# A change to a kernel

A Trainium2 kernel in raw Bass. Each change is traced through the code before it is run; then its result is given, and at the end why.

## The kernel

This version passes the check below. Parts that the changes do not touch are left out, as marked.

~~~python
# ... lines 1 to 10 stand in the diff
    B, C, IMG, _ = x.shape
    _, TXT, D = txt.shape
    PATCH = 16
    SIDE = IMG // PATCH
    NP = SIDE * SIDE
    NI = NP + 1
    T = NI + TXT
    PD = tok_w.shape[1]
    KT = PD // P
    KD = D // P
    E, _, H = w_1.shape
    KH = H // P
    GB = 4
    NG = B // GB
# ... lines 25 to 30 stand in the diff
            return ctx.enter_context(nc.sbuf_tensor(name, shape, dt))
        def sem(name):
# ... lines 33 to 88 stand in the diff
        iota_ready = sem("iota_ready")
        consts_ready = sem("consts_ready")
        tokw_in = sem("tokw_in")
        x_in = [sem(f"x_in{c}") for c in range(C)]
        w_in = sem("w_in")
        small_in = sem("small_in")
# ... lines 95 to 100 left out
        tok_mm = sem("tok_mm")
# ... lines 102 to 118 left out
        num_mm = sem("num_mm")
        fin_done = sem("fin_done")
        stats2_done = sem("stats2_done")
        rstd2_done = sem("rstd2_done")
        norm2_done = sem("norm2_done")
        y2T_mm = sem("y2T_mm")
        y2T_done = sem("y2T_done")
        router_mm = sem("router_mm")
        logit_done = sem("logit_done")
# ... lines 128 to 148 stand in the diff
        def _(sp):
            sp.dma_start(tok_w_rows[:], tok_w.rearrange("(m p) d -> p m d", p=P)).then_inc(tokw_in, 16)
            for c in range(C):
                for r in range(SIDE):
                    sp.dma_start(x_rows[r * B:(r + 1) * B, c].rearrange("b y w -> b (y w)"),
# ... lines 154 to 170 stand in the diff
            pool.memset(ident[:], 0.0).then_inc(ident_set, 1)
            pool.memset(causal_f[:], 1.0).then_inc(ident_set, 1)
            pool.wait_ge(ident_set, 2)
            pool.affine_select(out=ident[:], in_=ident[:], compare_op=ALU.not_equal, fill=1.0, base=0,
                               pattern=[[-1, P]], channel_multiplier=1).then_inc(ident_ready, 1)
            pool.affine_select(out=causal_f[:], in_=causal_f[:], compare_op=ALU.is_ge, fill=0.0, base=0,
                               pattern=[[1, T]], channel_multiplier=-1).then_inc(causal_ready, 1)
# ... lines 178 to 188 stand in the diff
                    b = s
                    pool.wait_ge(stats1_done, b + 1)
                    pool.tensor_scalar(rstd1[:, b:b + 1], mv1[:, b, 1:2], LN_EPS, None, ALU.add).then_inc(pool_step, 1)
                    steps += 1
                    pool.wait_ge(pool_step, steps)
                    pool.tensor_tensor(rstd1[:, b:b + 1], rstd1[:, b:b + 1], neg_half[:], ALU.pow).then_inc(rstd1_done, 1)
                if s >= 5 and (s - 5) % GB == 0 and g < NG:
                    pool.wait_ge(proj_done, 6 * g + 6)
                    pool.tensor_scalar(aT[:], aT[:], A_EPS, None, ALU.add).then_inc(a_done, 1)
                    pool.wait_ge(scan_done, g + 1)
                    pool.tensor_tensor(kT[:, g % 2], kT[:, g % 2], gT[:], ALU.mult).then_inc(wk_done, 1)
                if 0 <= s - 9 < B:
                    b = s - 9
                    pool.wait_ge(stats2_done, b + 1)
                    pool.tensor_scalar(rstd2[:, b:b + 1], mv2[:, b, 1:2], LN_EPS, None, ALU.add).then_inc(pool_step, 1)
# ... lines 204 to 209 stand in the diff
                tiles.append((512, tok_wT[:, 2 * n:2 * n + 2, :], None))
            for c in range(C):
                for half in range(2):
                    for w in range(2):
                        k = 2 * c + half
                        tiles.append((W3 * ROWS, patches[:, k, :, :, w * W3:(w + 1) * W3].rearrange("p b r w -> p w r b"), W3))
# ... lines 216 to 224 left out
        def _(act):
            act.dma_start(w_rows[:, 0], w_q.rearrange("(m p) d -> p m d", p=P)).then_inc(w_in, 16)
            act.dma_start(w_rows[:, 1], w_k.rearrange("(m p) d -> p m d", p=P)).then_inc(w_in, 16)
            act.dma_start(w_rows[:, 2], w_a.rearrange("(m p) d -> p m d", p=P)).then_inc(w_in, 16)
            act.dma_start(w_rows[:, 3], w_v.rearrange("(m p) d -> p m d", p=P)).then_inc(w_in, 16)
            act.dma_start(pos_rows[:], pos[0]).then_inc(rows_in, 16)
            act.dma_start(add_rows[1:NI, :], tok_b.rearrange("(a d) -> a d", a=1).to_broadcast([NP, D])).then_inc(rows_in, 16)
            act.dma_start(add_rows[0:1, :], cls_token[0]).then_inc(rows_in, 16)
# ... lines 233 to 256 stand in the diff
                    g, i = b // GB, b % GB
                    act.wait_ge(yT_mm, b + 1)
                    if g >= 2:
                        act.wait_ge(v_mm, GB * (g - 1))
                    nc.scalar.activation(xT[:, g % 2, :, i * T:(i + 1) * T],
                                         bank[1][:, 0:KD * T].rearrange("p (k t) -> p k t", k=KD),
                                         ACT.Copy).then_inc(xT_done, 1)
                    if i == GB - 1:
                        for j in range(6):
                            w, m = j // 2, j % 2
                            act.wait_ge(proj_mm, 6 * g + j + 1)
                            if j == 0 and g >= 2:
                                act.wait_ge(score_mm, GB * (g - 1))
                            if w == 2 and g >= 1:
                                act.wait_ge(scan_done, g)
                            dst = (qT[:, g % 2, m], kT[:, g % 2, m], aT[:, m])[w]
                            nc.scalar.activation(dst, bank[2 + j % 2][:, 0:GT], ACT.Sigmoid if w == 2 else ACT.Relu,
                                                 bias=bias_cols[:, w, m:m + 1]).then_inc(proj_done, 1)
# ... lines 275 to 296 stand in the diff
            def step(ins):
                ins.then_inc(dve_step, 1)
                steps[0] += 1
                dve.wait_ge(dve_step, steps[0])
            dve.wait_ge(rows_in, 48)
            step(nc.vector.tensor_tensor(pos_rows[:], pos_rows[:], add_rows[:], ALU.add))
            dve.wait_ge(causal_ready, 1)
            nc.vector.tensor_copy(causal[:], causal_f[:]).then_inc(dve_step, 1)
            steps[0] += 1
            for c in range(C):
                dve.wait_ge(x_in[c], 16 * SIDE)
                nc.vector.tensor_copy(x_cols[:, c].rearrange("p w y x -> p y w x"),
                                      x_rows[:, c].rearrange("p y (w x) -> p y w x", x=PATCH)).then_inc(x_sorted, 1)
            for n, (width, dst, parts) in enumerate(setup_tiles()):
# ... lines 311 to 325 stand in the diff
                    nc.vector.tensor_tensor(h[0:NI, b, :], bank[0][0:NI, 0:D], pos_rows[:], ALU.add).then_inc(h0_done, 1)
                    dve.wait_ge(h0_done, b + 1)
                    ln_stats(b, mv1, stats1_done, 0)
# ... lines 329 to 360 left out
                if 0 <= s - 9 < B:
# ... lines 362 to 365 left out
                    nc.vector.scalar_tensor_tensor(out=h[:, b, :], in0=bank[6][0:T, 0:D], scalar=den[:, b % 2, 1:2],
                                                   in1=h[:, b, :], op0=ALU.mult, op1=ALU.add).then_inc(fin_done, 1)
                    dve.wait_ge(fin_done, b + 1)
                    ln_stats(b, mv2, stats2_done, 1)
                if 0 <= s - 10 < B:
                    b = s - 10
                    dve.wait_ge(rstd2_done, b + 1)
                    dve.wait_ge(stats2_done, b + 1)
                    if b >= 2:
                        dve.wait_ge(y2T_mm, b - 1)
                    nc.vector.tensor_scalar(y2[:, b % 2], h[:, b, :], mv2[:, b, 0:1], rstd2[:, b:b + 1],
                                            ALU.subtract, ALU.mult).then_inc(norm2_done, 1)
# ... lines 378 to 417 stand in the diff
            def tile_free(n):
                if n >= 6:
                    m = n - 6
# ... lines 421 to 423 left out
            for t in range(3):
                tile_free(n)
                for k in range(2):
                    for m in range(KD):
                        ins = nc.tensor.transpose(bank[n % 6][:, (2 * k + m) * P:(2 * k + m + 1) * P],
# ... lines 429 to 455 left out
            for i in range(4):
                tile_free(n)
                for k in range(KD):
                    for m in range(KD):
                        ins = nc.tensor.transpose(bank[n % 6][:, (2 * k + m) * P:(2 * k + m + 1) * P],
                                                  w_rows[:, i, m, k * P:(k + 1) * P], ident[:])
                ins.then_inc(turned, 1)
                n += 1
# ... lines 464 to 477 stand in the diff
                if 0 <= s - 2 < B:
                    b = s - 2
                    g = b // GB
# ... lines 481 to 483 left out
                    for k in range(KD):
                        ins = nc.tensor.transpose(bank[1][:, k * T:(k + 1) * T], y[:, b % 2, k * P:(k + 1) * P], ident[0:T, 0:T])
# ... lines 486 to 504 left out
                if 0 <= s - 8 < B:
# ... lines 506 to 511 left out
                    for k in range(KD):
                        ins = nc.tensor.matmul(bank[5][0:T, 0:T], kT[:, g % 2, k, i * T:(i + 1) * T], qT[:, g % 2, k, i * T:(i + 1) * T],
                                               start=(k == 0), stop=(k == KD - 1))
                    ins.then_inc(score_mm, 1)
                if 0 <= s - 9 < B:
                    b = s - 9
                    pe.wait_ge(mask_done, b + 1)
# ... lines 519 to 524 stand in the diff
                    pe.wait_ge(norm2_done, b + 1)
                    if b:
                        pe.wait_ge(y2T_done, b)
                    for k in range(KD):
                        ins = nc.tensor.transpose(bank[7][:, k * T:(k + 1) * T], y2[:, b % 2, k * P:(k + 1) * P], ident[0:T, 0:T])
                    ins.then_inc(y2T_mm, 1)
                if 0 <= s - 12 < B:
# ... lines 532 to 579 stand in the diff
_OUTS = [((16, 114, 256), 'float32')]
def kernel(**inputs):
    import numpy as _np
    import concourse.bacc as _bacc
    from concourse import mybir as _mybir
    from concourse.bass_utils import run_bass_kernel_spmd as _run
# ... lines 586 to 591 left out
    for i, (shape, dtype) in enumerate(_OUTS):
# ... lines 593 to 597 left out
~~~

## The check

Each version is built for the chip and then run in the instruction-level simulator with its race detector on. The run must end, and the outputs must be finite and agree with the reference within bounds. A version can fail by a data race, a semaphore race, a deadlock, NaN or inf, wrong values, a read of memory that it has not written, or a refusal by the build. The simulator fills memory that was never written with NaN and refuses most reads of bytes that still belong to an earlier tile.

## Change 1, to the kernel above

~~~diff
--- before.py
+++ after.py
@@ -1,10 +1,14 @@
 from contextlib import ExitStack
+import numpy as np
 import concourse.bass as bass
 from concourse import mybir
 F32 = mybir.dt.float32
 U32 = mybir.dt.uint32
+BF16 = mybir.dt.bfloat16
+F32R = mybir.dt.float32r
 ALU = mybir.AluOpType
 ACT = mybir.ActivationFunctionType
+AX = mybir.AxisListType
 P = 128
 def fusion_block(nc, x, txt, tok_w, tok_b, cls_token, pos, w_q, b_q, w_k, b_k, w_v, b_v, w_a, b_a,
                  w_r, b_r, w_1, b_1, w_2, b_2, out):
@@ -25,6 +29,11 @@
     GT = GB * T
     ROWS = B * SIDE
     W3 = SIDE // 2
+    CAP = -(-B * T // P)
+    NBLK = E * CAP + 1
+    NT = (2 * B * T - E) // P + E
+    WCH = KD * H
+    NX = 6
     LN_EPS, A_EPS, DEN_EPS = 1e-5, 1e-6, 1e-6
     with ExitStack() as ctx:
         def sb(name, shape, dt=F32):
@@ -33,56 +42,81 @@
             return ctx.enter_context(nc.semaphore(name))
         bank = [ctx.enter_context(nc.psum_tensor(f"bank{i}", [P, 512], F32)) for i in range(8)]
         ident = sb("ident", [P, P])
-        causal = sb("causal", [P, T], U32)
-        causal_f = sb("causal_f", [P, T])
-        iota8 = sb("iota8", [P, E])
-        x_rows = sb("x_rows", [ROWS, C, PATCH, IMG])
-        x_cols = sb("x_cols", [ROWS, C, SIDE, PATCH, PATCH])
-        patches = sb("patches", [P, KT, B, SIDE, SIDE])
-        tok_w_rows = sb("tok_w_rows", [P, KD, PD])
-        tok_wT = sb("tok_wT", [P, KT, D])
-        w_rows = sb("w_rows", [P, 4, KD, D])
-        wT = sb("wT", [P, 4, KD, D])
+        h = sb("h", [T, B, D])
+        dest_f = sb("dest_f", [T, GB, 2])
+        dest = sb("dest", [T, B, 2], U32)
+        payload = sb("payload", [T, B, 2], U32)
+        top8 = sb("top8", [T, B, 8])
+        idx8 = sb("idx8", [T, GB, 8], U32)
+        idx_f = sb("idx_f", [T, GB, 2])
+        gap = sb("gap", [T, B])
+        gate2 = sb("gate2", [T, 2, B])
+        iota8 = sb("iota8", [T, E])
+        region0 = sb("region0", [T, E])
+        before = sb("before", [T, T], BF16)
+        ones_b = sb("ones_b", [T, T], BF16)
+        picked = sb("picked", [T, 2, GB, E])
+        picked_b = sb("picked_b", [T, B, E], BF16)
+        slot_of = sb("slot_of", [T, GB, E])
+        logit = sb("logit", [T, GB, E])
+        tile_no = sb("tile_no", [NT, 1])
+        steps_of = sb("steps_of", [NT, CAP])
+        counts = sb("counts", [NT, E])
+        over = sb("over", [NT, E, CAP])
+        ntiles = sb("ntiles", [NT, E])
+        upto = sb("upto", [NT, E])
+        passed = sb("passed", [NT, 2, E])
+        of_tile = sb("of_tile", [NT, 3])
+        block_u = sb("block_u", [NT, 1], U32)
+        expert_row = sb("expert_row", [1, NT], U32)
+        ids_u = sb("ids_u", [NT, P], U32)
+        ids_f = sb("ids_f", [NT, P])
+        id_col = sb("id_col", [P, NT])
+        wrap = sb("wrap", [P, NT])
+        put_idx = sb("put_idx", [P, NT], U32)
+        get_idx = sb("get_idx", [P, NT], U32)
+        b1_all = sb("b1_all", [P, E, H])
+        b2_all = sb("b2_all", [P, E, D])
+        raw = sb("raw", [P, 2, WCH])
+        gathered = sb("gathered", [P, NX, D])
         bias_cols = sb("bias_cols", [P, 3, KD])
-        bv_all = sb("bv_all", [T, D])
         br_all = sb("br_all", [T, E])
         wr = sb("wr", [P, KD, E])
-        pos_rows = sb("pos_rows", [NI, D])
-        add_rows = sb("add_rows", [NI, D])
-        tokT = sb("tokT", [P, KD, B, NI])
-        h = sb("h", [T, B, D])
         stats = sb("stats", [T, 2, 6])
         mv1 = sb("mv1", [T, B, 2])
         mv2 = sb("mv2", [T, B, 2])
         rstd1 = sb("rstd1", [T, B])
         rstd2 = sb("rstd2", [T, B])
         neg_half = sb("neg_half", [T, 1])
-        y = sb("y", [T, 2, D])
-        y2 = sb("y2", [T, 2, D])
-        xT = sb("xT", [P, 2, KD, GT])
-        qT = sb("qT", [P, 2, KD, GT])
-        kT = sb("kT", [P, 2, KD, GT])
-        aT = sb("aT", [P, KD, GT])
-        gT = sb("gT", [P, KD, GT])
-        zeros = sb("zeros", [P, T])
-        v = sb("v", [T, 2 * GB, D + 1])
-        sT = sb("sT", [T, 2, T])
         den = sb("den", [T, 2, 2])
-        y2T = sb("y2T", [P, KD, B * T])
-        top8 = sb("top8", [T, B, 8])
-        idx8 = sb("idx8", [T, B, 8], U32)
-        logit = sb("logit", [T, 2, E])
-        idx_f = sb("idx_f", [T, B, 2])
-        gap = sb("gap", [T, B])
-        gate2 = sb("gate2", [T, 2, B])
-        onehot = sb("onehot", [T, 2, B, E])
-        gates = sb("gates", [T, B, E])
-        gatesT = sb("gatesT", [E, 2, T])
-        b2_rows = sb("b2_rows", [E, D])
-        b1_cols = sb("b1_cols", [P, E, KH])
-        w1s = sb("w1s", [P, 2, KD, H])
-        w2s = sb("w2s", [P, 2, KH, D])
-        hT = sb("hT", [P, 2, KH, GT])
+        def size(tensors):
+            return sum(mybir.dt.size(dt) * int(np.prod(shape[1:])) for _, shape, dt in tensors)
+        def shared(firsts, thens):
+            assert size(firsts) <= size(thens), (size(firsts), size(thens))
+            with ExitStack() as inner:
+                first = [inner.enter_context(nc.sbuf_tensor(*t)) for t in firsts]
+            return first, [ctx.enter_context(nc.sbuf_tensor(*t)) for t in thens]
+        tokens_only = [("w_rows", [P, 4, KD, D], F32), ("add_rows", [NI, D], F32), ("y", [T, 2, D], F32), ("y2", [T, 2, D], F32),
+                       ("zero_rows", [P, D], F32), ("empty_ids", [NBLK, P], U32), ("causal", [P, T], U32),
+                       ("causal_f", [P, T], F32), ("bv_all", [T, D], F32), ("pos_rows", [NI, D], F32)]
+        experts_only = [("xT_hi", [P, 2, KD, P], F32R), ("xT_lo", [P, 2, KD, P], F32R), ("h_rows", [P, 2, H], F32),
+                        ("hT_hi", [P, 2, KH, P], F32R), ("hT_lo", [P, 2, KH, P], F32R), ("y_rows", [P, 2, D], F32)]
+        (w_rows, add_rows, y, y2, zero_rows, empty_ids, causal, causal_f, bv_all, pos_rows), \
+            (xT_hi, xT_lo, h_rows, hT_hi, hT_lo, y_rows) = shared(tokens_only, experts_only)
+        weights = [("weights", [P, E, 2, 2, WCH], F32R)]
+        patches_only = [("x_rows", [ROWS, C, PATCH, IMG], F32), ("x_cols", [ROWS, C, SIDE, PATCH, PATCH], F32),
+                        ("patches", [P, KT, B, SIDE, SIDE], F32), ("tok_w_rows", [P, KD, PD], F32), ("tok_wT", [P, KT, D], F32)]
+        gap_words = (size(weights) // 2 - size(patches_only)) // 4
+        attention_only = [("wT", [P, 4, KD, D], F32), ("xT", [P, 2, KD, GT], F32), ("qT", [P, 2, KD, GT], F32),
+                          ("kT", [P, 2, KD, GT], F32), ("aT", [P, KD, GT], F32), ("gT", [P, KD, GT], F32),
+                          ("v", [T, 2 * GB, D + 1], F32), ("tokT", [P, KD, B, NI], F32), ("y2T", [P, 2, KD, T], F32),
+                          ("sT", [T, 2, T], F32), ("zeros", [P, T], F32)]
+        (x_rows, x_cols, patches, tok_w_rows, tok_wT, _, wT, xT, qT, kT, aT, gT, v, tokT, y2T, sT, zeros), (w_all,) = shared(
+            patches_only + [("between", [P, gap_words], F32)] + attention_only, weights)
+        back = gathered[0:T, 0:4, :].rearrange("t (i k) d -> t i k d", i=2)
+        x_tok = nc.dram_tensor("x_tok", [B * T + P, D], F32).ap()
+        slot_ids = nc.dram_tensor("slot_ids", [NBLK * P, 1], U32).ap()
+        y_tok = nc.dram_tensor("y_tok", [2 * B * T + P, D], F32).ap()
         ident_set = sem("ident_set")
         ident_ready = sem("ident_ready")
         causal_ready = sem("causal_ready")
@@ -128,21 +162,48 @@
         top_done = sem("top_done")
         gap_done = sem("gap_done")
         gate_sig = sem("gate_sig")
-        gates_done = sem("gates_done")
-        gT_mm = sem("gT_mm")
-        gT_done = sem("gT_done")
-        b2_mm = sem("b2_mm")
-        b2_added = sem("b2_added")
         dve_step = sem("dve_step")
         pool_step = sem("pool_step")
-        w1_in = [sem(f"w1_in{i}") for i in range(2)]
-        w2_in = [sem(f"w2_in{i}") for i in range(2)]
+        zeroed = sem("zeroed")
+        empty_in = sem("empty_in")
+        x_tok_put = sem("x_tok_put")
+        bias_in = sem("bias_in")
+        picked_done = sem("picked_done")
+        rank_mm = sem("rank_mm")
+        slot_read = sem("slot_read")
+        dest_done = sem("dest_done")
+        ids_put = sem("ids_put")
+        count_mm = sem("count_mm")
+        block_done = sem("block_done")
+        expert_mm = sem("expert_mm")
+        expert_done = sem("expert_done")
+        ids_in = sem("ids_in")
+        ids_f_done = sem("ids_f_done")
+        ids_mm = sem("ids_mm")
+        idx_done = sem("idx_done")
+        raw_in = [sem(f"raw_in{i}") for i in range(2)]
+        hi_done = sem("hi_done")
+        lo_done = sem("lo_done")
+        got = [sem(f"got{i}") for i in range(2)]
+        put = [sem(f"put{i}") for i in range(2)]
+        tx_mm = sem("tx_mm")
+        xhi_done = sem("xhi_done")
+        xlo_done = sem("xlo_done")
         up_mm = sem("up_mm")
-        up_done = sem("up_done")
+        h_done = sem("h_done")
+        th_mm = sem("th_mm")
+        hhi_done = sem("hhi_done")
+        hlo_done = sem("hlo_done")
         down_mm = sem("down_mm")
-        down_done = sem("down_done")
+        y_done = sem("y_done")
+        back_in = [sem(f"back_in{i}") for i in range(4)]
+        mixed = sem("mixed")
         stored = sem("stored")
-        SLOTS = B + 12
+        SLOTS = B + 13
+        NCH = 2 * E
+        EARLY = NCH // 2
+        def w_part(n, part):
+            return w_all[:, n // 2, part, n % 2, :]
         NSETUP = 3 + C * 2 * 2 + 4
         block = ctx.enter_context(nc.Block())
         @block.sync
@@ -154,17 +215,41 @@
                                  x[:, c, r * PATCH:(r + 1) * PATCH, :].rearrange("b y w -> b (y w)")).then_inc(x_in[c], 16)
             for b in range(B):
                 sp.dma_start(h[NI:T, b, :], txt[b]).then_inc(txt_in, 16)
-            def load_expert(e):
-                sp.dma_start(w1s[:, e % 2], w_1[e].rearrange("(k p) n -> p k n", p=P)).then_inc(w1_in[e % 2], 16)
-                sp.dma_start(w2s[:, e % 2], w_2[e].rearrange("(k p) n -> p k n", p=P)).then_inc(w2_in[e % 2], 16)
-            load_expert(0)
-            load_expert(1)
-            for e in range(2, E):
-                sp.wait_ge(down_mm, (e - 1) * B)
-                load_expert(e)
+            sp.wait_ge(zeroed, 2)
+            sp.dma_start(x_tok[B * T:B * T + P], zero_rows[:]).then_inc(empty_in, 16)
+            sp.dma_start(slot_ids.rearrange("(n p) a -> n (p a)", p=P), empty_ids[:]).then_inc(empty_in, 16)
+            sp.dma_start(b1_all[:], b_1.rearrange("(a e) n -> a e n", a=1).to_broadcast([P, E, H])).then_inc(bias_in, 16)
+            sp.dma_start(b2_all[:], b_2.rearrange("(a e) n -> a e n", a=1).to_broadcast([P, E, D])).then_inc(bias_in, 16)
+            def load_matrix(n):
+                if n >= 2:
+                    sp.wait_ge(lo_done, n - 1)
+                m, w = (w_1, w_2)[n % 2], n // 2
+                sp.dma_start(raw[:, n % 2].rearrange("p (k n) -> p k n", k=(KD, KH)[n % 2]),
+                             m[w].rearrange("(k p) n -> p k n", p=P)).then_inc(raw_in[n % 2], 16)
+            load_matrix(0)
+            load_matrix(1)
+            n = 2
             for b in range(B):
-                sp.wait_ge(down_done, (E - 1) * B + b + 1)
-                sp.dma_start(out[b], h[:, b, :]).then_inc(stored, 16)
+                sp.wait_ge(norm2_done, b + 1)
+                sp.dma_start(x_tok[b * T:(b + 1) * T], y2[:, b % 2]).then_inc(x_tok_put, 16)
+                if n < EARLY and b >= 1:
+                    load_matrix(n)
+                    n += 1
+            while n < NCH:
+                load_matrix(n)
+                n += 1
+            for i in range(2):
+                sp.wait_ge(put[i], 16 * (NT // 2))
+            for b in range(B):
+                if b >= 2:
+                    sp.wait_ge(mixed, b - 1)
+                for k in range(2):
+                    sp.dma_start(back[:, b % 2, k], y_tok[(k * B + b) * T:(k * B + b + 1) * T]).then_inc(back_in[2 * (b % 2) + k], 16)
+                if b:
+                    sp.wait_ge(mixed, b)
+                    sp.dma_start(out[b - 1], h[:, b - 1, :]).then_inc(stored, 16)
+            sp.wait_ge(mixed, B)
+            sp.dma_start(out[B - 1], h[:, B - 1, :]).then_inc(stored, 16)
             sp.wait_ge(stored, 16 * B)
         @block.gpsimd
         def _(pool):
@@ -178,11 +263,41 @@
             pool.iota(iota8[:], pattern=[[1, E]], base=0, channel_multiplier=0,
                       allow_small_or_imprecise_dtypes=True).then_inc(iota_ready, 1)
             pool.memset(neg_half[:], -0.5).then_inc(pool_step, 1)
+            pool.memset(zero_rows[:], 0.0).then_inc(zeroed, 1)
+            pool.iota(empty_ids[:], pattern=[[1, P]], base=2 * B * T, channel_multiplier=0).then_inc(zeroed, 1)
             pool.memset(zeros[:], 0.0).then_inc(consts_ready, 1)
             pool.memset(v[:, :, D:D + 1], 1.0).then_inc(consts_ready, 1)
             pool.memset(sT[:], 0.0).then_inc(consts_ready, 1)
             pool.memset(tokT[:, :, :, 0:1], 0.0).then_inc(consts_ready, 1)
-            steps = 1
+            pool.iota(payload[:], pattern=[[T, B], [B * T, 2]], base=0, channel_multiplier=1).then_inc(consts_ready, 1)
+            pool.iota(region0[:], pattern=[[CAP * P, E]], base=0, channel_multiplier=0,
+                      allow_small_or_imprecise_dtypes=True).then_inc(consts_ready, 1)
+            pool.iota(tile_no[:], pattern=[[1, 1]], base=0, channel_multiplier=1,
+                      allow_small_or_imprecise_dtypes=True).then_inc(consts_ready, 1)
+            pool.iota(steps_of[:], pattern=[[P, CAP]], base=0, channel_multiplier=0,
+                      allow_small_or_imprecise_dtypes=True).then_inc(consts_ready, 1)
+            pool.memset(ones_b[:], 1.0).then_inc(consts_ready, 1)
+            pool.memset(before[:], 1.0).then_inc(pool_step, 1)
+            pool.wait_ge(pool_step, 2)
+            pool.affine_select(out=before[:], in_=before[:], compare_op=ALU.is_gt, fill=0.0, base=0,
+                               pattern=[[1, T]], channel_multiplier=-1).then_inc(consts_ready, 1)
+            steps = 2
+            def split(n, with_hi):
+                pool.wait_ge(raw_in[n % 2], 16 * (n // 2 + 1))
+                if with_hi:
+                    pool.tensor_copy(w_part(n, 0), raw[:, n % 2]).then_inc(hi_done, 1)
+                pool.wait_ge(hi_done, n + 1)
+                if n:
+                    pool.wait_ge(lo_done, n)
+                pool.tensor_tensor(w_part(n, 1), raw[:, n % 2], w_part(n, 0).bitcast(F32), ALU.subtract).then_inc(lo_done, 1)
+            def put_ids(g):
+                if g == 0:
+                    pool.wait_ge(empty_in, 32)
+                pool.wait_ge(dest_done, g + 1)
+                for b in range(g * GB, (g + 1) * GB):
+                    for k in range(2):
+                        pool.indirect_dma_start(out=slot_ids, out_offset=bass.IndirectOffsetOnAxis(ap=dest[:, b, k:k + 1], axis=0),
+                                                in_=payload[:, b, k:k + 1], in_offset=None).then_inc(ids_put, 16)
             for s in range(SLOTS):
                 g = (s - 5) // GB
                 if s < B:
@@ -204,6 +319,33 @@
                     steps += 1
                     pool.wait_ge(pool_step, steps)
                     pool.tensor_tensor(rstd2[:, b:b + 1], rstd2[:, b:b + 1], neg_half[:], ALU.pow).then_inc(rstd2_done, 1)
+                if s >= 16 and (s - 16) % GB == 0 and (s - 16) // GB < NG:
+                    put_ids((s - 16) // GB)
+                if 9 <= s < 9 + EARLY:
+                    pool.wait_ge(tok_mm, 4)
+                    split(s - 9, True)
+            pool.wait_ge(ids_put, 16 * 2 * B)
+            pool.wait_ge(block_done, 1)
+            pool.indirect_dma_start(out=ids_u[:], out_offset=None, in_=slot_ids.rearrange("(n p) a -> n (p a)", p=P),
+                                    in_offset=bass.IndirectOffsetOnAxis(ap=block_u[:], axis=0)).then_inc(ids_in, 16)
+            def gather(i):
+                if i >= 2:
+                    pool.wait_ge(got[i % 2], 16 * (i // 2))
+                if i >= NX:
+                    pool.wait_ge(tx_mm, i - NX + 1)
+                pool.indirect_dma_start(out=gathered[:, i % NX, :], out_offset=None, in_=x_tok,
+                                        in_offset=bass.IndirectOffsetOnAxis(ap=get_idx[:, i:i + 1], axis=0)).then_inc(got[i % 2], 16)
+            pool.wait_ge(idx_done, 1)
+            pool.wait_ge(x_tok_put, 16 * B)
+            pool.wait_ge(empty_in, 32)
+            for i in range(NX):
+                gather(i)
+            for i in range(NT):
+                pool.wait_ge(y_done, i + 1)
+                pool.indirect_dma_start(out=y_tok, out_offset=bass.IndirectOffsetOnAxis(ap=put_idx[:, i:i + 1], axis=0),
+                                        in_=y_rows[:, i % 2], in_offset=None).then_inc(put[i % 2], 16)
+                if i + NX < NT:
+                    gather(i + NX)
         def setup_tiles():
             tiles = []
             for n in range(3):
@@ -233,24 +375,22 @@
             with nc.allow_non_contiguous_dma(reason="biases"):
                 for i, bias in enumerate((b_q, b_k, b_a)):
                     act.dma_start(bias_cols[:, i, :], bias.rearrange("(m p) -> p m", p=P)).then_inc(small_in, 16)
-                act.dma_start(b1_cols[:], b_1.rearrange("e (m p) -> p e m", p=P)).then_inc(small_in, 16)
             act.dma_start(bv_all[:], b_v.rearrange("(a d) -> a d", a=1).to_broadcast([T, D])).then_inc(small_in, 16)
             act.dma_start(br_all[:], b_r.rearrange("(a d) -> a d", a=1).to_broadcast([T, E])).then_inc(small_in, 16)
             act.dma_start(wr[:], w_r.rearrange("(k p) e -> p k e", p=P)).then_inc(small_in, 16)
-            act.dma_start(b2_rows[:], b_2).then_inc(small_in, 16)
             for n, (width, dst, parts) in enumerate(setup_tiles()):
                 if n % 2 == 0:
                     act.wait_ge(turned, n + 1)
                     nc.scalar.activation(dst, tile_view(n, width, parts), ACT.Copy).then_inc(moved_act, 1)
                 if n == 2 + 12:
-                    act.wait_ge(consts_ready, 4)
+                    act.wait_ge(consts_ready, 10)
                     for j in range(4):
                         m, half = j // 2, j % 2
                         act.wait_ge(tok_mm, j + 1)
                         nc.scalar.activation(tokT[:, m, half * 8:half * 8 + 8, 1:NI],
                                              bank[6 + j % 2][:, 0:8 * NP].rearrange("p (b n) -> p b n", b=8),
                                              ACT.Copy).then_inc(tok_moved, 1)
-            act.wait_ge(small_in, 16 * 8)
+            act.wait_ge(small_in, 16 * 6)
             for s in range(SLOTS):
                 if 0 <= s - 2 < B:
                     b = s - 2
@@ -275,22 +415,42 @@
                 if 0 <= s - 11 < B:
                     b = s - 11
                     act.wait_ge(y2T_mm, b + 1)
-                    nc.scalar.activation(y2T[:, :, b * T:(b + 1) * T],
+                    if b >= 2:
+                        act.wait_ge(router_mm, b - 1)
+                    nc.scalar.activation(y2T[:, b % 2],
                                          bank[7][:, 0:KD * T].rearrange("p (k t) -> p k t", k=KD),
                                          ACT.Copy).then_inc(y2T_done, 1)
             act.wait_ge(gap_done, 1)
             nc.scalar.activation(gate2[:, 0], gap[:], ACT.Sigmoid).then_inc(gate_sig, 1)
             nc.scalar.activation(gate2[:, 1], gap[:], ACT.Sigmoid, scale=-1.0).then_inc(gate_sig, 1)
-            for e in range(E):
-                for g in range(NG):
-                    u = e * NG + g
-                    for m in range(KH):
-                        n = u * KH + m
-                        act.wait_ge(up_mm, n + 1)
-                        if u >= 2:
-                            act.wait_ge(down_mm, (u - 1) * GB)
-                        nc.scalar.activation(hT[:, u % 2, m], bank[2 + m % 2][:, 0:GT], ACT.Relu,
-                                             bias=b1_cols[:, e, m:m + 1]).then_inc(up_done, 1)
+            for n in range(EARLY, NCH):
+                if n == EARLY:
+                    act.wait_ge(router_mm, B)
+                    act.wait_ge(num_mm, B)
+                act.wait_ge(raw_in[n % 2], 16 * (n // 2 + 1))
+                nc.scalar.activation(w_part(n, 0), raw[:, n % 2], ACT.Copy).then_inc(hi_done, 1)
+            def high_x(i, par, first=False):
+                act.wait_ge(tx_mm, i + 1)
+                if not first:
+                    act.wait_ge(up_mm, i - 1)
+                nc.scalar.activation(xT_hi[:, par], bank[par][:, 0:D].rearrange("p (k t) -> p k t", k=KD), ACT.Copy).then_inc(xhi_done, 1)
+            def high_h(i, par, first=False):
+                act.wait_ge(th_mm, i + 1)
+                if not first:
+                    act.wait_ge(down_mm, i - 1)
+                nc.scalar.activation(hT_hi[:, par], bank[4 + par][:, :].rearrange("p (k t) -> p k t", k=KH), ACT.Relu).then_inc(hhi_done, 1)
+            high_x(0, 0, True)
+            high_x(1, 1, True)
+            high_h(0, 0, True)
+            high_x(2, 0)
+            high_h(1, 1, True)
+            high_x(3, 1)
+            with act.Fori(2, NT - 2, 2) as i:
+                for u in range(2):
+                    high_h(i + u, u)
+                    high_x(i + u + 2, u)
+            high_h(NT - 2, 0)
+            high_h(NT - 1, 1)
         @block.vector
         def _(dve):
             steps = [0]
@@ -311,15 +471,42 @@
                 if n % 2 == 1:
                     dve.wait_ge(turned, n + 1)
                     nc.vector.tensor_copy(dst, tile_view(n, width, parts)).then_inc(moved_dve, 1)
-            dve.wait_ge(small_in, 16 * 8)
+            dve.wait_ge(small_in, 16 * 6)
             dve.wait_ge(iota_ready, 1)
-            dve.wait_ge(consts_ready, 4)
+            dve.wait_ge(consts_ready, 10)
             dve.wait_ge(dve_step, steps[0])
             dve.wait_ge(txt_in, 16 * B)
             def ln_stats(b, mv, done, j):
                 step(nc.vector.bn_stats(stats[:, j], h[:, b, :]))
                 nc.vector.bn_aggr(mv[:, b, :], stats[:, j]).then_inc(done, 1)
-            for s in range(SLOTS + 1):
+            def choose(g):
+                bs = slice(g * GB, (g + 1) * GB)
+                nc.vector.tensor_tensor(logit[:], bank[0][0:T, 256:256 + GB * E].rearrange("t (b e) -> t b e", b=GB),
+                                        br_all[:].rearrange("t (a e) -> t a e", a=1).to_broadcast([T, GB, E]), ALU.add).then_inc(logit_done, 1)
+                dve.wait_ge(logit_done, g + 1)
+                for i in range(GB):
+                    ins = nc.vector.max(top8[:, g * GB + i], logit[:, i])
+                step(ins)
+                for i in range(GB):
+                    ins = nc.vector.max_index(idx8[:, i], top8[:, g * GB + i], logit[:, i])
+                step(ins)
+                step(nc.vector.tensor_copy(idx_f[:], idx8[:, :, 0:2]))
+                for k in range(2):
+                    ins = nc.vector.tensor_tensor(picked[:, k], iota8[:].rearrange("t (a e) -> t a e", a=1).to_broadcast([T, GB, E]),
+                                                  idx_f[:, :, k:k + 1].to_broadcast([T, GB, E]), ALU.is_equal)
+                step(ins)
+                nc.vector.tensor_tensor(picked_b[:, bs], picked[:, 0], picked[:, 1], ALU.add).then_inc(picked_done, 1)
+            def place(g):
+                dve.wait_ge(rank_mm, g + 1)
+                nc.vector.tensor_tensor(slot_of[:], bank[6][0:T, 320:320 + GB * E].rearrange("t (b e) -> t b e", b=GB),
+                                        region0[:].rearrange("t (a e) -> t a e", a=1).to_broadcast([T, GB, E]), ALU.add).then_inc(slot_read, 1)
+                dve.wait_ge(slot_read, g + 1)
+                for k in range(2):
+                    ins = nc.vector.tensor_tensor(picked[:, k], picked[:, k], slot_of[:], ALU.mult)
+                step(ins)
+                step(nc.vector.tensor_reduce(dest_f[:].rearrange("t b k -> t k b"), picked[:], AX.X, ALU.add))
+                nc.vector.tensor_copy(dest[:, g * GB:(g + 1) * GB], dest_f[:]).then_inc(dest_done, 1)
+            for s in range(SLOTS):
                 if s < B:
                     b = s
                     dve.wait_ge(tokens_mm, b + 1)
@@ -378,40 +565,97 @@
                 if 0 <= s - 12 < B:
                     b = s - 12
                     dve.wait_ge(router_mm, b + 1)
-                    nc.vector.tensor_tensor(logit[:, b % 2], bank[0][0:T, 256:256 + E], br_all[:], ALU.add).then_inc(logit_done, 1)
-                    dve.wait_ge(logit_done, b + 1)
-                    step(nc.vector.max(top8[:, b], logit[:, b % 2]))
-                    nc.vector.max_index(idx8[:, b], top8[:, b], logit[:, b % 2]).then_inc(top_done, 1)
-            dve.wait_ge(top_done, B)
+                    if b % GB == GB - 1:
+                        choose(b // GB)
+                if s >= 16 and (s - 16) % GB == 0 and (s - 16) // GB < NG:
+                    place((s - 16) // GB)
+            dve.wait_ge(count_mm, 1)
+            step(nc.vector.tensor_copy(counts[:], bank[5][0:NT, 0:E]))
+            step(nc.vector.tensor_tensor(over[:], counts[:].rearrange("i (e a) -> i e a", a=1).to_broadcast([NT, E, CAP]),
+                                         steps_of[:].rearrange("i (a j) -> i a j", a=1).to_broadcast([NT, E, CAP]), ALU.is_gt))
+            step(nc.vector.tensor_reduce(ntiles[:], over[:], AX.X, ALU.add))
+            step(nc.vector.tensor_tensor_scan(upto[:], ntiles[:], zeros[0:NT, 0:E], 0.0, ALU.add, ALU.add))
+            step(nc.vector.tensor_scalar(passed[:, 0], upto[:], tile_no[:], None, ALU.is_le))
+            step(nc.vector.tensor_tensor(passed[:, 1], passed[:, 0], ntiles[:], ALU.mult))
+            step(nc.vector.tensor_reduce(of_tile[:, 0:2], passed[:], AX.X, ALU.add))
+            step(nc.vector.tensor_scalar(of_tile[:, 2:3], of_tile[:, 0:1], float(CAP), tile_no[:], ALU.mult, ALU.add))
+            nc.vector.tensor_scalar(block_u[:], of_tile[:, 2:3], of_tile[:, 1:2], float(NBLK - 1), ALU.subtract, ALU.min).then_inc(block_done, 1)
             nc.vector.tensor_tensor(gap[:], top8[:, :, 0], top8[:, :, 1], ALU.subtract).then_inc(gap_done, 1)
-            step(nc.vector.tensor_copy(idx_f[:], idx8[:, :, 0:2]))
-            for j in range(2):
-                ins = nc.vector.tensor_tensor(onehot[:, j], iota8[0:T, :].rearrange("t (a e) -> t a e", a=1).to_broadcast([T, B, E]),
-                                              idx_f[:, :, j:j + 1].to_broadcast([T, B, E]), ALU.is_equal)
-            step(ins)
+            dve.wait_ge(expert_mm, 1)
+            nc.vector.tensor_scalar(expert_row[:], bank[4][0:1, 0:NT], float(E - 1), None, ALU.min).then_inc(expert_done, 1)
+            dve.wait_ge(ids_in, 16)
+            nc.vector.tensor_copy(ids_f[:], ids_u[:]).then_inc(ids_f_done, 1)
+            dve.wait_ge(ids_mm, 1)
+            step(nc.vector.tensor_copy(id_col[:], bank[6][:, 0:NT]))
+            nc.vector.tensor_copy(put_idx[:], id_col[:])
+            step(nc.vector.tensor_scalar(wrap[:], id_col[:], float(B * T), -float(B * T), ALU.is_ge, ALU.mult))
+            nc.vector.tensor_tensor(get_idx[:], id_col[:], wrap[:], ALU.add).then_inc(idx_done, 1)
+            for n in range(EARLY, NCH):
+                dve.wait_ge(hi_done, n + 1)
+                nc.vector.tensor_tensor(w_part(n, 1), raw[:, n % 2], w_part(n, 0).bitcast(F32), ALU.subtract).then_inc(lo_done, 1)
+            dve.wait_ge(bias_in, 32)
+            dve.wait_ge(empty_in, 32)
+            dve.wait_ge(x_tok_put, 16 * B)
+            dve.wait_ge(expert_done, 1)
+            def low_x(i, par):
+                dve.wait_ge(xhi_done, i + 1)
+                nc.vector.tensor_tensor(xT_lo[:, par], bank[par][:, 0:D].rearrange("p (k t) -> p k t", k=KD),
+                                        xT_hi[:, par].bitcast(F32), ALU.subtract).then_inc(xlo_done, 1)
+            def hidden(i, par, e, first=False):
+                dve.wait_ge(up_mm, i + 1)
+                if not first:
+                    dve.wait_ge(th_mm, i - 1)
+                nc.vector.tensor_tensor(h_rows[:, par], bank[2 + par][:, :], b1_all[:, e, :], ALU.add).then_inc(h_done, 1)
+            def low_h(i, par):
+                dve.wait_ge(hhi_done, i + 1)
+                nc.vector.scalar_tensor_tensor(out=hT_lo[:, par], in0=bank[4 + par][:, :].rearrange("p (k t) -> p k t", k=KH), scalar=0.0,
+                                               in1=hT_hi[:, par].bitcast(F32), op0=ALU.max, op1=ALU.subtract).then_inc(hlo_done, 1)
+            def result(i, par, e, first=False, halves=None):
+                dve.wait_ge(down_mm, i + 1)
+                if not first:
+                    dve.wait_ge(put[par], halves)
+                nc.vector.tensor_tensor(y_rows[:, par], bank[6 + par][:, 0:D], b2_all[:, e, :], ALU.add).then_inc(y_done, 1)
+            def expert(i):
+                return dve.value_load(expert_row[0:1, bass.ds(i, 1)], min_val=0, max_val=E - 1)
+            low_x(0, 0)
+            hidden(0, 0, expert(0), True)
+            low_x(1, 1)
+            low_h(0, 0)
+            hidden(1, 1, expert(1), True)
+            low_x(2, 0)
+            low_h(1, 1)
+            hidden(2, 0, expert(2))
+            low_x(3, 1)
+            result(0, 0, expert(0), True)
+            low_h(2, 0)
+            hidden(3, 1, expert(3))
+            low_x(4, 0)
+            result(1, 1, expert(1), True)
+            with dve.Fori(3, NT - 3, 2) as i:
+                for u in range(2):
+                    par = (1 + u) % 2
+                    low_h(i + u, par)
+                    hidden(i + u + 1, 1 - par, expert(i + u + 1))
+                    low_x(i + u + 2, par)
+                    result(i + u - 1, 1 - par, expert(i + u - 1), halves=(i - 1) * 8)
+            for i in range(NT - 3, NT):
+                low_h(i, i % 2)
+                if i + 1 < NT:
+                    hidden(i + 1, (i + 1) % 2, expert(i + 1))
+                if i + 2 < NT:
+                    low_x(i + 2, i % 2)
+                result(i - 1, (i - 1) % 2, expert(i - 1), halves=16 * ((i - 1) // 2))
+            result(NT - 1, (NT - 1) % 2, expert(NT - 1), halves=16 * ((NT - 1) // 2))
             dve.wait_ge(gate_sig, 2)
-            for j in range(2):
-                ins = nc.vector.tensor_tensor(onehot[:, j], onehot[:, j],
-                                              gate2[:, j].rearrange("t (b a) -> t b a", a=1).to_broadcast([T, B, E]), ALU.mult)
-            step(ins)
-            nc.vector.tensor_tensor(gates[:], onehot[:, 0], onehot[:, 1], ALU.add).then_inc(gates_done, 1)
-            dve.wait_ge(gates_done, 1)
             for b in range(B):
-                dve.wait_ge(gT_mm, b + 1)
-                if b >= 2:
-                    dve.wait_ge(b2_mm, b - 1)
-                nc.vector.tensor_copy(gatesT[:, b % 2], bank[0][0:E, 0:T]).then_inc(gT_done, 1)
-                dve.wait_ge(b2_mm, b + 1)
-                nc.vector.tensor_tensor(h[:, b, :], bank[1][0:T, 0:D], h[:, b, :], ALU.add).then_inc(b2_added, 1)
-            dve.wait_ge(b2_added, B)
-            for e in range(E):
-                for b in range(B):
-                    n = e * B + b
-                    dve.wait_ge(down_mm, n + 1)
-                    if e:
-                        dve.wait_ge(down_done, n - B + 1)
-                    nc.vector.scalar_tensor_tensor(out=h[:, b, :], in0=bank[4 + n % 4][0:T, 0:D], scalar=gates[:, b, e:e + 1],
-                                                   in1=h[:, b, :], op0=ALU.mult, op1=ALU.add).then_inc(down_done, 1)
+                for k in range(2):
+                    dve.wait_ge(back_in[2 * (b % 2) + k], 16 * (b // 2 + 1))
+                    ins = nc.vector.scalar_tensor_tensor(out=h[:, b, :], in0=back[:, b % 2, k], scalar=gate2[:, k, b:b + 1],
+                                                         in1=h[:, b, :], op0=ALU.mult, op1=ALU.add)
+                    if k == 0:
+                        step(ins)
+                    else:
+                        ins.then_inc(mixed, 1)
         @block.tensor
         def _(pe):
             pe.wait_ge(ident_ready, 1)
@@ -464,14 +708,12 @@
             pe.wait_ge(moved_act, (NSETUP + 1) // 2)
             pe.wait_ge(moved_dve, NSETUP // 2)
             pe.wait_ge(tok_moved, 4)
-            pe.wait_ge(small_in, 16 * 8)
-            for s in range(SLOTS + 1):
+            pe.wait_ge(small_in, 16 * 6)
+            for s in range(SLOTS):
                 if s < B:
                     b = s
                     if b:
                         pe.wait_ge(h0_done, b)
-                    if b > 12:
-                        pe.wait_ge(logit_done, b - 12)
                     for m in range(KD):
                         ins = nc.tensor.transpose(bank[0][0:NI, m * P:(m + 1) * P], tokT[:, m, b, :], ident[:])
                     ins.then_inc(tokens_mm, 1)
@@ -519,6 +761,8 @@
                     pe.wait_ge(v_done, b + 1)
                     if b:
                         pe.wait_ge(fin_done, b)
+                    if s > 16:
+                        pe.wait_ge(slot_read, (s - 17) // GB + 1)
                     nc.tensor.matmul(bank[6][0:T, 0:D + 1], sT[:, b % 2], v[:, b % (2 * GB), :], start=True, stop=True).then_inc(num_mm, 1)
                 if 0 <= s - 11 < B:
                     b = s - 11
@@ -532,48 +776,83 @@
                     b = s - 12
                     pe.wait_ge(y2T_done, b + 1)
                     pe.wait_ge(h0_done, min(B, b + 13))
-                    if b:
-                        pe.wait_ge(logit_done, b)
+                    if b >= GB:
+                        pe.wait_ge(logit_done, b // GB)
+                    col = 256 + (b % GB) * E
                     for k in range(KD):
-                        ins = nc.tensor.matmul(bank[0][0:T, 256:256 + E], y2T[:, k, b * T:(b + 1) * T], wr[:, k, :],
+                        ins = nc.tensor.matmul(bank[0][0:T, col:col + E], y2T[:, b % 2, k, :], wr[:, k, :],
                                                start=(k == 0), stop=(k == KD - 1))
                     ins.then_inc(router_mm, 1)
-            pe.wait_ge(gates_done, 1)
+                if s >= 16 and (s - 16) % GB == 0 and (s - 16) // GB < NG:
+                    g = (s - 16) // GB
+                    pe.wait_ge(picked_done, g + 1)
+                    pe.wait_ge(fin_done, min(B, s - 8))
+                    for b in range(g * GB, (g + 1) * GB):
+                        col = 320 + (b % GB) * E
+                        for a in range(b + 1):
+                            ins = nc.tensor.matmul(bank[6][0:T, col:col + E], (before if a == b else ones_b)[:], picked_b[:, a, :],
+                                                   start=(a == 0), stop=(a == b))
+                    ins.then_inc(rank_mm, 1)
             for b in range(B):
-                if b:
-                    pe.wait_ge(gT_done, b)
-                nc.tensor.transpose(bank[0][0:E, 0:T], gates[:, b, :], ident[0:T, 0:T]).then_inc(gT_mm, 1)
-                pe.wait_ge(gT_done, b + 1)
-                if b:
-                    pe.wait_ge(b2_added, b)
-                nc.tensor.matmul(bank[1][0:T, 0:D], gatesT[:, b % 2], b2_rows[:], start=True, stop=True).then_inc(b2_mm, 1)
-            def down(e, g):
-                u = e * NG + g
-                pe.wait_ge(up_done, (u + 1) * KH)
-                for i in range(GB):
-                    n = e * B + g * GB + i
-                    if n >= 4:
-                        pe.wait_ge(down_done, n - 3)
+                ins = nc.tensor.matmul(bank[5][0:NT, 0:E], ones_b[:, 0:NT], picked_b[:, b, :], start=(b == 0), stop=(b == B - 1))
+            ins.then_inc(count_mm, 1)
+            pe.wait_ge(block_done, 1)
+            nc.tensor.transpose(bank[4][0:1, 0:NT], of_tile[:, 0:1], ident[0:NT, 0:NT]).then_inc(expert_mm, 1)
+            pe.wait_ge(ids_f_done, 1)
+            pe.wait_ge(slot_read, NG)
+            nc.tensor.transpose(bank[6][:, 0:NT], ids_f[:], ident[0:NT, 0:NT]).then_inc(ids_mm, 1)
+            def turn_x(i, par, got_value, first=False):
+                pe.wait_ge(got[par], got_value)
+                if not first:
+                    pe.wait_ge(xlo_done, i - 1)
+                for k in range(KD):
+                    ins = nc.tensor.transpose(bank[par][:, k * P:(k + 1) * P], rows_of(i)[:, k * P:(k + 1) * P], ident[:])
+                ins.then_inc(tx_mm, 1)
+            PASSES = ((0, 0), (0, 1), (1, 0))
+            def up(i, par, first=False):
+                e = pe.value_load(expert_row[0:1, bass.ds(i, 1)], min_val=0, max_val=E - 1)
+                pe.wait_ge(lo_done, 2 * e + 2)
+                pe.wait_ge(xlo_done, i + 1)
+                if not first:
+                    pe.wait_ge(h_done, i - 1)
+                for n, (a, c) in enumerate(PASSES):
+                    for k in range(KD):
+                        ins = nc.tensor.matmul(bank[2 + par][:, :], (xT_hi, xT_lo)[a][:, par, k, :], w_all[:, e, c, 0, k * H:(k + 1) * H],
+                                               start=(n + k == 0), stop=(n == 2 and k == KD - 1))
+                ins.then_inc(up_mm, 1)
+            def turn_h(i, par, first=False):
+                pe.wait_ge(h_done, i + 1)
+                if not first:
+                    pe.wait_ge(hlo_done, i - 1)
+                for k in range(KH):
+                    ins = nc.tensor.transpose(bank[4 + par][:, k * P:(k + 1) * P], h_rows[:, par, k * P:(k + 1) * P], ident[:])
+                ins.then_inc(th_mm, 1)
+            def down(i, par, first=False):
+                e = pe.value_load(expert_row[0:1, bass.ds(i, 1)], min_val=0, max_val=E - 1)
+                pe.wait_ge(hlo_done, i + 1)
+                if not first:
+                    pe.wait_ge(y_done, i - 1)
+                for n, (a, c) in enumerate(PASSES):
                     for k in range(KH):
-                        ins = nc.tensor.matmul(bank[4 + n % 4][0:T, 0:D], hT[:, u % 2, k, i * T:(i + 1) * T], w2s[:, e % 2, k, :],
-                                               start=(k == 0), stop=(k == KH - 1))
-                    ins.then_inc(down_mm, 1)
-            for u in range(E * NG):
-                e, g = u // NG, u % NG
-                if g == 0:
-                    pe.wait_ge(w1_in[e % 2], 16 * (e // 2 + 1))
-                    pe.wait_ge(w2_in[e % 2], 16 * (e // 2 + 1))
-                for m in range(KH):
-                    n = u * KH + m
-                    if n >= 2:
-                        pe.wait_ge(up_done, n - 1)
-                    for k in range(KD):
-                        ins = nc.tensor.matmul(bank[2 + m % 2][:, 0:GT], w1s[:, e % 2, k, m * P:(m + 1) * P],
-                                               y2T[:, k, g * GT:(g + 1) * GT], start=(k == 0), stop=(k == KD - 1))
-                    ins.then_inc(up_mm, 1)
-                if u:
-                    down((u - 1) // NG, (u - 1) % NG)
-            down(E - 1, NG - 1)
+                        ins = nc.tensor.matmul(bank[6 + par][:, 0:D], (hT_hi, hT_lo)[a][:, par, k, :], w_all[:, e, c, 1, k * D:(k + 1) * D],
+                                               start=(n + k == 0), stop=(n == 2 and k == KH - 1))
+                ins.then_inc(down_mm, 1)
+            def rows_of(i):
+                return gathered[:, i % NX, :]
+            pe.wait_ge(expert_done, 1)
+            pe.wait_ge(idx_done, 1)
+            turn_x(0, 0, 16, True)
+            turn_x(1, 1, 16, True)
+            up(0, 0, True)
+            for i in range(NT):
+                turn_h(i, i % 2, i < 2)
+                if i + 1 < NT:
+                    up(i + 1, (i + 1) % 2, i < 1)
+                if i + 2 < NT:
+                    turn_x(i + 2, i % 2, 16 * (i // 2 + 2))
+                if i:
+                    down(i - 1, (i - 1) % 2, i < 3)
+            down(NT - 1, (NT - 1) % 2)
 _INS = ['x', 'txt', 'L0_tok_W', 'L0_tok_b', 'L0_tok_cls_token', 'L0_tok_pos_embedding', 'L0_attn_W_q', 'L0_attn_b_q',
         'L0_attn_W_k', 'L0_attn_b_k', 'L0_attn_W_v', 'L0_attn_b_v', 'L0_attn_W_a', 'L0_attn_b_a', 'L0_ffn_Wr', 'L0_ffn_br',
         'L0_ffn_W1', 'L0_ffn_b1', 'L0_ffn_W2', 'L0_ffn_b2']
~~~

### Trace

1. Hunks in order.
   - Header: imports, BF16, F32R, AX.
   - Sizes: CAP, NBLK, NT, WCH, NX.
   - Buffers: per-group router tensors, `raw`, `gathered`, two `shared` overlays (token scratch under expert scratch, attention under `w_all`), three DRAM scratch tensors.
   - Semaphores: gates and w1/w2 ones go. `x_tok_put`, `empty_in`, `got`, `put`, `lo_done`, `back_in` and others arrive.
   - SP: stores zero rows, empty ids and each `y2[:, b % 2]`; loads weights into `raw`; reads results back.
   - Pool: iotas, `split`, `put_ids`, gathers and scatters.
   - ACT: `y2T` becomes two slots; high parts of weights and activations.
   - DVE: `choose`, `place`, block arithmetic, low parts, biases, final mix.
   - PE: router columns by group, rank and count matmuls, expert passes on banks 0 to 7.

2. Sizes. The output gives B=16, T=114, D=256, KD=2. `bank[2 + par][:, :]` receives H columns, so H=512, KH=4, WCH=1024. The setup loops give C=3, KT=6. The printed lines do not fix E or IMG; E=8 is assumed because `top8` and `idx8` hold eight. Then CAP=15, NBLK=121, NT=3640//128+8=36.
   `w_all` is 8·2·2·1024·4 = 131072 bytes. With SIDE=8, `patches_only` would be 24576·3+12288 = 86016, above half of `w_all`, making `gap_words` negative. With SIDE=6 (TXT=77) it is 18432+18432+13824+12288 = 62976, leaving a gap of 640 words. T=114 allows both, so is a negative shape real? The inputs' shapes are not printed. Of these two, only SIDE=6 suits the deliberate half-split, so it is taken as likely, with a little doubt kept.

3. Space. `tokens_only` is 8192+1024+2048+2048+1024+512+456+456+1024+1024 = 17808; `experts_only` is 18432, so the assertion holds. With SIDE=6, `attention_only` is 53528 against 65536 for the upper half. Large tensors: 131072+18432+16384 (h)+16384 (b1_all)+8192 (b2_all)+8192 (raw)+6144 (gathered) = 204800. The small tensors sum to 5988. Total 210788, under about 208 KiB by about 2,000 bytes; rounding to 32 bytes adds roughly 300.

4. Is an early weight written over live patches? Chunks 0 to 7 are experts 0 to 3, bytes 0 to 65535, exactly patches plus gap. Pool runs `pool.wait_ge(tok_mm, 4)` before `split`, after the last reader of `patches` and `tok_wT`. Later chunks cover attention tensors; ACT waits `router_mm` 16 and `num_mm` 16 first.

5. `raw` slots. Load n waits `lo_done` n-1, meaning chunk n-2 is fully split. Load 2 waits 1, load 15 waits 14. Pool and ACT wait `raw_in[n % 2]` at 16·(n//2+1), and only one load per parity is outstanding.

6. The new store of normalised tokens. SP runs `sp.wait_ge(norm2_done, b + 1)`, then `sp.dma_start(x_tok[b * T:(b + 1) * T], y2[:, b % 2]).then_inc(x_tok_put, 16)`. The read of `y2` therefore happens asynchronously in a DMA. `y2` has two slots. Who protects a slot before the next write?
   - b=0: DVE at s=10 writes slot 0; `norm2_done` is 1; DMA 0 reads slot 0.
   - b=1: slot 1 is written and DMA 1 issued.
   - b=2: DVE at s=12 waits `rstd2_done` 3, `stats2_done` 3 and `dve.wait_ge(y2T_mm, b - 1)` = 1, then writes slot 0.
   `y2T_mm` 1 covers only the PE transpose of token block 0. It says nothing about DMA 0.

7. Can another chain carry DMA 0's completion to that write? `x_tok_put` is new, so unchanged left-out lines cannot wait on it. Its printed waits are `pool.wait_ge(x_tok_put, 16 * B)` before the gathers and `dve.wait_ge(x_tok_put, 16 * B)` before the expert phase, both after the slot loops. `rstd2` on Pool depends on `stats2_done`. SP itself does not wait for an earlier store; `load_matrix` waits `lo_done` only. A middle trip, b=9: DVE waits `y2T_mm` 8, with no term from DMA 7 on the same slot. Last, b=15: DMA 13 likewise. The hazard holds for these three rewrites.
   The Trainium skill's DMA page says the semaphore increment is what shows that a DMA has landed, and that its fixed cost is about 2 µs. No order between a DMA's source read and a DVE write follows from queue issue. A slow DMA could put block b+2 rows in place of block b.

8. Overlay of token scratch. `hT_hi` covers `add_rows`, `y` and part of `y2`; `hT_lo` covers the rest of `y2`, `zero_rows`, `empty_ids`. DVE waits `empty_in` 32 and `x_tok_put` 256 before the first `low_x` and `hidden`, and ACT's `high_h` follows `th_mm`, which follows `h_done`. This late reuse is ordered, unlike the slot reuse in step 7.

9. Bank 6 sharing. Rank matmuls at s=16 wait `fin_done` 8, and the next numerator at s=17 waits `slot_read` (17-17)//4+1 = 1. At s=21 the value is 2, and `place(1)` ran at s=20. DVE reaches `fin` for b=7 before `place(0)` in the same trip, so no cycle forms. Bank 0's group columns are reused only after `logit_done` b//GB.

10. `y2T` two slots: ACT waits `router_mm` b-1 for b≥2, which closes its reuse. `picked` is written by `choose(0)` at s=15, used by `place(0)` at s=16, and rewritten at s=19.

11. Expert loop. `gather(i)` for i≥6 waits `tx_mm` i-5, covering slot i%6. `result` waits `put[par]`: at i=3 the loop calls result(2) with (3-1)·8 = 16 and result(3) with 16, one earlier store on each parity. At i=31, 240 serves results 30 and 31, with 15 earlier stores each. SP waits 288 on both before reading `y_tok`. These counts agree.

12. Weighing. Doubts about the build (inferred IMG, a tight space sum) have no line that fails. The unordered pair in step 7 is present whatever the dimensions: DMA 0 reads `y2` slot 0 while DVE writes block 2 with only `y2T_mm` awaited for that slot. The race detector needs only the missing order, and the first pair arises at s=12, before the routing and expert phases. The forecast is a data race on `y2`.

Verdict before the run: it fails with a data race (chance of passing: 5 in 100).

### Result

The version failed with a data race.

~~~text
RaceCondition: Single-core race (core 0)
WRITE(y2) without proper synchronization with prior op READ(y2) that updates x_tok_put to 16, but this WRITE only waited on x_tok_put >= 0. The prior op is SDMA packets on HWDGE queue of SP (qSPDynamicHW) engines 0,1,2,3,4,5 (#41 on engine 0).
Prior Instruction I-95 :  SP DMACopy wait:S[norm2_done]>=1 out=[dt.float32@x_tok_set:[[256, 114], [1, 256]]] in=[dt.float32@y2_set:[[512, 114], [1, 256]]] queue=qSPDynamicHW mode=Copy oob_is_err=True cce_op=AluOpType.bypass single_packet=False ant_dge_precooked=True  update:S[x_tok_put]+=16
Current Instruction I-1390 : DVE TensorScalarPtr wait:S[y2T_mm]>=1 out=[dt.float32@y2_set:[[512, 114], [1, 256]]] in=[dt.float32@h_set+512:[[4096, 114], [1, 256]], dt.float32@mv2_set+4:[[32, 114], [1, 1]], dt.float32@rstd2_set+2:[[16, 114], [1, 1]]] op0=AluOpType.subtract reverse0=False op1=AluOpType.mult reverse1=False apply_transpose=False is_tensor_scalar_addr=False is_scalar_tensor_tensor=False is_tensor_tensor_scan=False negate_second_output=False  update:S[norm2_done]++1
~~~

## Trying a fix

Step 6 found this fault: I-95 is SP's store of block 0 from `y2` slot 0, and I-1390 is DVE's write of block 2, awaiting only `y2T_mm` 1. The repair needs `x_tok_put` on DVE, plus chained stores, because blocks b-1 and b-2 otherwise increment that one semaphore unordered.

~~~diff
--- before.py
+++ after.py
@@ -232,4 +232,6 @@
             for b in range(B):
                 sp.wait_ge(norm2_done, b + 1)
+                if b:
+                    sp.wait_ge(x_tok_put, 16 * b)
                 sp.dma_start(x_tok[b * T:(b + 1) * T], y2[:, b % 2]).then_inc(x_tok_put, 16)
                 if n < EARLY and b >= 1:
@@ -561,4 +563,5 @@
                     if b >= 2:
                         dve.wait_ge(y2T_mm, b - 1)
+                        dve.wait_ge(x_tok_put, 16 * (b - 1))
                     nc.vector.tensor_scalar(y2[:, b % 2], h[:, b, :], mv2[:, b, 0:1], rstd2[:, b:b + 1],
                                             ALU.subtract, ALU.mult).then_inc(norm2_done, 1)
~~~

At block b, DVE counts stores 0 to b-2. Store b-1 can add only after SP has seen those counts, so the threshold cannot be filled early. SP needs only earlier norms and splits, which leaves no cycle. No buffer grows. The remaining risk is a fault hidden behind the first, such as `lo_done` passing from Pool to DVE, the indirect transfers or the expert loops; their printed counts agree. Chance of passing: 76 in 100.

The patched version failed with a data race.

~~~text
RaceCondition: Single-core race (core 0)
WRITE(y_tok) without proper synchronization with prior op WRITE(y_tok) that updates put1 to 272, but this WRITE only waited on put1 >= 256. Both are SDMA packets (numbered per (queue, engine) ring, over the whole run, in the order their producers registered them): prior is packet #102 on SWDGE queue 0 (qPoolDynamic) engine 2; current is packet #103 on SWDGE queue 0 (qPoolDynamic) engine 2: same ring (engine 2), but no packet from #102 up to (not including) #103 carries DMB or WB, and a bit on the later packet itself orders nothing before it. Remedy: DMB or WB on the earlier packet (or one betw [cut]
[cut]
~~~

### A second try, on top of the first

The `y2` race is gone, and a fault that it hid now shows. The message, cut after its first remedy, says that a `y_tok` write awaits `put1` 256, while the prior write raises it to 272. 272 is 16·17, the scatter of tile 33. `result(33)` awaits 16·16 = 256, so the scatter of tile 34 inherits only that plus `put0`. Each scatter is thus ordered after the one two tiles back, never after its neighbour. `empty_ids` gives each empty block the rows 2·B·T+p, and `block_u` is capped at NBLK-1, so surplus tiles share those rows; tiles 33 and 34 are likely such. The Trainium skill's DMA page says that sharing an engine's queue does not order two writes. The repair makes Pool await the neighbour's full count before each scatter, covering partly filled neighbours too.

~~~diff
--- before.py
+++ after.py
@@ -345,4 +345,6 @@
             for i in range(NT):
                 pool.wait_ge(y_done, i + 1)
+                if i:
+                    pool.wait_ge(put[(i - 1) % 2], 16 * ((i - 1) // 2 + 1))
                 pool.indirect_dma_start(out=y_tok, out_offset=bass.IndirectOffsetOnAxis(ap=put_idx[:, i:i + 1], axis=0),
                                         in_=y_rows[:, i % 2], in_offset=None).then_inc(put[i % 2], 16)
~~~

Scatter 34 now awaits `put1` 272, and scatter 35 awaits `put0` 288. The next increment of the awaited parity is issued by Pool after that wait, so no uncounted one can intrude. Each awaited scatter is already issued, so no cycle forms. Rows within one scatter are unique by p. SP's final readback still waits for all tiles. The run reached the last tiles, leaving mainly readback, mixing and the output values as risks. Chance of passing: 87 in 100.

The patched version passed the check.

The run confirms both orders in the simulator; the patched version was not run on a chip. The patch cures both races. It gives up the overlap of neighbouring `x_tok` stores and of neighbouring `y_tok` scatters, including those of full tiles, which share no row. No try guessed at left-out lines. No other place to mend shows in the printed code.

## Why change 1 failed

Before the change PE was the only reader of `y2`, so `dve.wait_ge(y2T_mm, b - 1)` protected its two-slot reuse. The change added a second, asynchronous reader. The rule stands in the Trainium skill's DMA page: only the full completion count shows that a DMA is done. A chip could be harmed: a late store would write block b+2's rows as block b's tokens. How often is not run.

The second fault is also a missing wait for a DMA's completion, here between two writes. Two DMAs that write the same bytes need the later one ordered after the earlier one's completion, as by awaiting its full count; a semaphore per parity orders each scatter only after the one two tiles back. The shared rows start at 2·B·T = 3648, and SP reads `y_tok` only below that, so this overlap could not have changed `out` on a chip. The added wait supplies the missing order between the two writes, but since nothing reads the shared rows, for `out` it only quiets the check. The cure of the fault that could harm `out` is the first patch. The run does not show which kind of tile 33 is: it may be surplus, as the second try held likely, or a partly filled tile, whose unused slots name such rows too.

The trace in hindsight. The forecast of the first failure was right. Steps 6 and 7 decided it. Step 11 checked the `put` counts, which agree, but did not ask whether neighbouring scatters name common rows; that pair showed only once the first race was gone.

Recounted: 5988 small bytes, 210788 in total, about 2,000 to spare, and 288 on each `put`. E=8 and SIDE=6 in steps 2 and 3 were assumed from unprinted shapes. The runs show that the build went through, so the sum and the sign of `gap_words` caused no refusal. The count of 272 on `put1` requires at least 34 tiles, which agrees with NT=36. Neither assumed value is confirmed by this. The patched version passed.

To carry over. When a change adds a DMA that reads a rotating buffer, check that the next writer of that slot waits for that DMA's full completion, on a semaphore kept per slot or with the DMAs chained, and not only for the old reader. When DMAs scatter through index lists, check also whether any two that no wait orders can name the same rows, padding rows included.
